# A change to a kernel

A Trainium2 kernel in Tile for eight cores. Each change is traced through the code before it is run; then its result is given, and at the end why.

## The inputs

From the reference program:

~~~python
kernel_name = 'mk_conv_seq_d2_conv_nchw64_d6ac4a'
~~~

The reference program's inputs, by name, type and shape, before any split over the cores:

~~~text
x: bfloat16 [8, 64, 256, 256]
L0_conv_gauss_kernel: bfloat16 [9, 9]
L0_conv_w1: bfloat16 [64, 32]
L0_conv_b1: bfloat16 [32]
L0_conv_w2: bfloat16 [32, 1]
L0_conv_b2: bfloat16 [1]
L1_conv_Ws: bfloat16 [9, 64]
L1_conv_bs: bfloat16 [9]
L1_conv_W1: bfloat16 [12, 64]
L1_conv_b1: bfloat16 [12]
L1_conv_W2: bfloat16 [576, 12]
L1_conv_b2: bfloat16 [576]
L1_conv_std_ch: bfloat16 [576]
L1_conv_Wc: bfloat16 [64, 64, 3, 3]
L1_conv_bc: bfloat16 [64]
~~~

## The kernel

This version passes the check below.

~~~python
import numpy as np
import ml_dtypes
import concourse.bass as bass
import concourse.tile as tile
from concourse import mybir
from concourse.libnrt import (
    PhysicalAddress,
    get_dma_mask_from_physical,
    logical_to_physical_core_id,
)
BF = mybir.dt.bfloat16
F32 = mybir.dt.float32
ALU = mybir.AluOpType
ACT = mybir.ActivationFunctionType
PSUM = bass.MemoryType.PSUM
C = 64
H = 256
W = 256
HID = 32
STD_SPATIAL = 1.4142135623730951 / 3
NBAND = 16
NUNIT = 33
GROUPS = [2, 2, 4, 6, 6, 6, 7]
PIECES = [2] * 14 + [1] * 4
POOL_BLOCKS = 16
ON_ACT = (1, 3, 4)
SLOT_MODE = "ADPDPDPDA"
LOAD_AHEAD = 14
NX, NY = 17, 5
def input_shard_spec():
    return {"x": (("core_a", "core_b", "hbm"), None, None, None)}
class _InOrder:
    def __init__(self, tc, engine):
        self._tc, self._engine = tc, engine
    def __getattr__(self, name):
        call = getattr(self._engine, name)
        def pinned(*a, **k):
            return self._tc.keep_in_program_order(call(*a, **k))
        return pinned
def _constants():
    p = np.arange(128)
    ident = np.eye(128)
    ones_row = np.zeros((128, 127))
    ones_row[:, 63] = 1.0
    sw = np.zeros((128, 124))
    for q in range(2):
        for s in range(2):
            base = 64 * q + 32 * s
            sw[base : base + 9, 60 + 2 * q + s] = 1.0 / 8.0
    rb = np.zeros((128, 16 * 128))
    for ug in range(16):
        for q in range(2):
            for s in range(2):
                c0 = ug * 128 + 64 * q + 32 * s
                rb[4 * ug + 2 * q + s, c0 : c0 + 32] = 1.0
    tapmask = np.zeros((128, 9))
    for t in range(9):
        tapmask[p % 32 == t, t] = 1.0
    bfc = np.concatenate([ident, ones_row, sw, rb], axis=1)
    avg = np.zeros((128, 128))
    avg[p[:, None] % 64 == p[None, :] % 64] = 0.5
    fc = np.concatenate([avg, tapmask], axis=1)
    return bfc.astype(ml_dtypes.bfloat16), fc.astype(np.float32)
def kernel(tc: tile.TileContext, ins: dict, outs: list) -> None:
    nc = tc.nc
    V, S, G, PE, SP = nc.vector, nc.scalar, nc.gpsimd, nc.tensor, nc.sync
    x = ins["x"]
    out = outs[0]
    bfc_np, fc_np = _constants()
    bfc_d = nc.inline_tensor(bfc_np, name="bfc")
    fc_d = nc.inline_tensor(fc_np, name="fc")
    td = nc.dram_tensor("td", [23 * 24], BF)
    a_d = [nc.dram_tensor(f"a_d{g}", [2, 16, 512], BF) for g in range(4)]
    rz_d = [nc.dram_tensor(f"rz_d{i}", [2, 2048], BF) for i in range(NBAND)]
    enh_d = nc.dram_tensor("enh_d", [C, H, W], BF)
    land = nc.dram_tensor("land", [7, C, H * W], BF)
    npiece = len(PIECES)
    with tc.tile_pool(name="const", bufs=1) as cp:
        bfc = cp.tile(list(bfc_np.shape), BF, name="bfc")
        fc = cp.tile(list(fc_np.shape), F32, name="fcc")
        ident = bfc[:, 0:128]
        onesw = bfc[:, 128:255]
        sw = bfc[:, 255:379]
        rb = bfc[:, 379 : 379 + 2048].rearrange("p (g m)->p g m", g=16)
        avg = fc[:, 0:128]
        tapmask = fc[:, 128:137]
        stats = cp.tile([128, 4 * NBAND, 6], F32, name="stats")
        w = {}
        env = locals()
        env["prepare"] = lambda: _prepare(tc, ins, cp, env)
        _stage_a(tc, ins, cp, env)
        with tc.collective(
            replica_groups=[list(range(8))], shared_outs=[land[:, :, :]], sems=npiece
        ) as cc:
            _stage_b(tc, ins, outs, cp, cc, env)
def _prepare(tc, ins, cp, env):
    nc = tc.nc
    V, G, PE = (_InOrder(tc, e) for e in (nc.vector, nc.gpsimd, nc.tensor))
    tapmask, ident = env["tapmask"], env["ident"]
    w = env["w"]
    for name, shape, dt in (
        ("wst", [128, 9], BF), ("bcb", [128, 1], BF), ("bsr", [128, 9], BF), ("wcn", [64, 576], BF),
        ("w1t", [64, 12], BF), ("b1r", [128, 12], BF), ("w2r", [128, 9, 12], BF), ("b2r", [128, 9], BF),
        ("sdr", [128, 9], BF), ("wsb", [128, 64], BF), ("bsc", [128, 1], F32), ("wc", [128, 6, 128], BF),
        ("bct", [128, 1], F32), ("twice", [128, 64], BF), ("wm", [128, 1], F32), ("bsm", [128, 1], F32),
        ("bsd", [128, 9], F32),
    ):
        w[name] = cp.tile(shape, dt, name=name)
    G.dma_start(out=w["bsr"][:], in_=bass.AP(ins["L1_conv_bs"], 0, [[0, 128], [1, 9]]))
    G.dma_start(out=w["wcn"][:], in_=ins["L1_conv_Wc"][:, :, :, :].rearrange("o c y x->o (c y x)"))
    G.dma_start(out=w["w1t"][:], in_=ins["L1_conv_W1"][:, :].rearrange("m c->c m"))
    G.dma_start(out=w["b1r"][:], in_=bass.AP(ins["L1_conv_b1"], 0, [[0, 128], [1, 12]]))
    for s in range(2):
        ps = slice(64 * s, 64 * s + 64)
        G.dma_start(out=w["wst"][ps, :], in_=ins["L1_conv_Ws"][:, :].rearrange("k c->c k"))
        G.dma_start(out=w["bcb"][ps, :], in_=ins["L1_conv_bc"][:].unsqueeze(1))
        G.dma_start(
            out=w["w2r"][ps].rearrange("c t m->c (t m)"),
            in_=ins["L1_conv_W2"][:, :].rearrange("(c t) m->c (t m)", t=9),
        )
        G.dma_start(out=w["b2r"][ps, :], in_=ins["L1_conv_b2"][:].rearrange("(c t)->c t", t=9))
        G.dma_start(out=w["sdr"][ps, :], in_=ins["L1_conv_std_ch"][:].rearrange("(c t)->c t", t=9))
    def layout(ptp):
        wst, wm, wsb, bsr, bsm, bsd, bsc, wcn, wc, bct, bcb, twice = (
            w[k] for k in ("wst", "wm", "wsb", "bsr", "bsm", "bsd", "bsc", "wcn", "wc", "bct", "bcb", "twice")
        )
        V.tensor_copy(bct[:], bcb[:])
        V.reduce_sum(wm[:], wst[:], axis=mybir.AxisListType.X)
        V.tensor_scalar(out=wm[:], in0=wm[:], scalar1=1.0 / 9, scalar2=None, op0=ALU.mult)
        V.memset(wsb[:], 0.0)
        for s in range(2):
            ps = slice(64 * s, 64 * s + 64)
            V.tensor_scalar(
                out=wsb[ps, 32 * s : 32 * s + 9], in0=wst[ps, :],
                scalar1=wm[ps, 0:1], scalar2=None, op0=ALU.subtract,
            )
        V.reduce_sum(bsm[:], bsr[:], axis=mybir.AxisListType.X)
        V.tensor_scalar(out=bsm[:], in0=bsm[:], scalar1=1.0 / 9, scalar2=None, op0=ALU.mult)
        V.tensor_scalar(out=bsd[:], in0=bsr[:], scalar1=bsm[:, 0:1], scalar2=None, op0=ALU.subtract)
        V.tensor_tensor(out=bsd[:], in0=bsd[:], in1=tapmask, op=ALU.mult)
        V.reduce_sum(bsc[:], bsd[:], axis=mybir.AxisListType.X)
        V.tensor_copy(twice[0:64, :], ident[0:64, 0:64])
        V.tensor_copy(twice[64:128, :], ident[64:128, 64:128])
        V.memset(wc[:], 0.0)
        wcv = wcn[:].rearrange("o (c t)->o c t", t=9)
        pw = ptp.tile([128, 14, 64], BF, name="pw", tag="pt")
        for t in range(9):
            for s in range(2):
                PE.transpose(
                    pw[64 * s : 64 * s + 64, t, :], wcv[:, :, t], ident[0:64, 0:64], tile_position=(0, 64 * s)
                )
        V.tensor_copy(wc[64:128, 0:3, 0:64], pw[64:128, 3:6, :])
        V.tensor_copy(wc[0:64, 3:6, 64:128], pw[0:64, 3:6, :])
        V.tensor_copy(wc[0:64, 0:3, 0:64], pw[0:64, 0:3, :])
        V.tensor_copy(wc[64:128, 0:3, 64:128], pw[64:128, 0:3, :])
        V.tensor_copy(wc[0:64, 3:6, 0:64], pw[0:64, 6:9, :])
        V.tensor_copy(wc[64:128, 3:6, 64:128], pw[64:128, 6:9, :])
    return layout
def _stage_a(tc, ins, cp, env):
    nc = tc.nc
    V, S, G, PE = (_InOrder(tc, e) for e in (nc.vector, nc.scalar, nc.gpsimd, nc.tensor))
    SP = _InOrder(tc, nc.sync)
    x = ins["x"]
    bfc, fc, ident, onesw, stats = (env[k] for k in ("bfc", "fc", "ident", "onesw", "stats"))
    td, a_d, rz_d, enh_d = (env[k] for k in ("td", "a_d", "rz_d", "enh_d"))
    with (
        tc.tile_pool(name="a1", bufs=1) as p1,
        tc.tile_pool(name="a2", bufs=2) as p2,
        tc.tile_pool(name="pk", bufs=1, space=PSUM) as pk,
        tc.tile_pool(name="pt", bufs=2, space=PSUM) as ptp,
        tc.tile_pool(name="pl", bufs=4, space=PSUM) as plp,
        tc.tile_pool(name="pz", bufs=1, space=PSUM) as pzp,
    ):
        xs = p1.tile([128, 33, 136, 8], BF, name="xs")
        def load_x(m, queue):
            xr = p2.tile([128, 20, W], BF, name="xr")
            o = 4 if m == 0 else 0
            n = 20 if m in (0, 7) else 16
            r0 = 16 * m
            for b in range(2):
                lo, hi = r0, r0 + 16
                if m == 0 and b == 1:
                    lo -= 4
                if m == 7 and b == 0:
                    hi += 4
                i0 = o - (r0 - lo)
                queue.dma_start(
                    out=xr[64 * b : 64 * b + 64, i0 : i0 + hi - lo, :],
                    in_=x[0, :, b * 128 + lo : b * 128 + hi, :],
                )
            if m == 0:
                G.memset(xr[0:64, 0:4, :], 0.0)
            if m == 7:
                G.memset(xr[64:128, 16:20, :], 0.0)
            return xr, o, n
        chunks = {0: load_x(0, SP), 1: load_x(1, SP)}
        tt = p1.tile([23, 24], BF, name="tt")
        V.memset(tt[:], 1e30)
        G.dma_start(out=tt[7:16, 7:16], in_=ins["L0_conv_gauss_kernel"][:, :])
        G.dma_start(out=td[:].rearrange("(a b)->a b", a=23), in_=tt[:])
        w1b = p1.tile([128, 64], BF, name="w1b")
        V.memset(w1b[:], 0.0)
        w2w = p1.tile([128, 238], BF, name="w2w")
        V.memset(w2w[:], 0.0)
        b1t = p1.tile([128, 1], BF, name="b1t")
        b2t = p1.tile([128, 1], BF, name="b2t")
        for b in range(2):
            S.dma_start(out=w1b[64 * b : 64 * b + 64, 32 * b : 32 * b + 32], in_=ins["L0_conv_w1"][:, :])
        S.dma_start(out=b1t[:], in_=bass.AP(ins["L0_conv_b1"], 0, [[0, 4], [1, 32], [1, 1]]))
        for g in range(4):
            q, b = g // 2, g % 2
            S.dma_start(
                out=w2w[32 * g : 32 * g + 32, 110 + 16 * b + q : 111 + 16 * b + q],
                in_=ins["L0_conv_w2"][:, :],
            )
        S.dma_start(out=b2t[:], in_=bass.AP(ins["L0_conv_b2"], 0, [[0, 128], [1, 1]]))
        SP.dma_start(out=bfc[:], in_=env["bfc_d"][:, :])
        grev = p1.tile([128, 2, 64], BF, name="grev")
        for r in range(8):
            for side, queue in enumerate((G, SP)):
                queue.dma_start(
                    out=grev[:, side, 8 * r : 8 * r + 8],
                    in_=bass.AP(td, 24 * r + 8 * side, [[24, 16], [1, 8], [1, 8]]),
                )
        S.dma_start(out=fc[:], in_=env["fc_d"][:, :])
        b1f = p1.tile([128, 1], F32, name="b1f")
        V.tensor_copy(b1f[:], b1t[:])
        b2f = p1.tile([128, 1], F32, name="b2f")
        V.tensor_scalar(out=b2f[:], in0=b2t[:], scalar1=20.0, scalar2=None, op0=ALU.mult)
        onec = p1.tile([128, 1], F32, name="onec")
        V.memset(onec[:], 1.0)
        gm = p1.tile([128, 2, 64], BF, name="gm")
        V.tensor_copy(gm[:], grev[:, :, ::-1])
        G.memset(xs[:, 0, :, 0:4], 0.0)
        G.memset(xs[:, 32, :, 4:8], 0.0)
        def strips(m):
            xr, o, n = chunks[m]
            d0 = 0 if m == 0 else 16 * m + 4
            v = xr[:, 0:n, 4:252].rearrange("p r (k d)->p k r d", d=8)
            G.tensor_copy(xs[:, 1:32, d0 : d0 + n, :], v)
            G.tensor_copy(xs[:, 0, d0 : d0 + n, 4:8], xr[:, 0:n, 0:4])
            G.tensor_copy(xs[:, 32, d0 : d0 + n, 0:4], xr[:, 0:n, 252:256])
        hss = {}
        def kmap_hidden(g, jj):
            m = 2 * g + jj // 4
            xr, o, n = chunks[m]
            hp = (plp if g == 0 else pk).tile([128, 512], F32, name="hp", tag="lp" if g == 0 else "hp")
            for q in range(2):
                r = o + 4 * (jj % 4) + 2 * q
                PE.matmul(
                    hp[64 * q : 64 * q + 64, :], w1b[:], xr[:, r : r + 2, :],
                    start=True, stop=True, tile_position=(0, 64 * q),
                )
            hs = p2.tile([128, 512], BF, name="hs", bufs=10)
            S.activation(hs[:], hp[:], ACT.Relu, bias=b1f[:, 0:1], scale=1.0)
            hss[(g, jj)] = hs
        def kmap_out(g):
            ksp = pk.tile([128, 128], F32, name="ksp", tag="hp")
            for jj in range(8):
                hs = hss.pop((g, jj))
                for ch in range(4):
                    off = 110 - 32 * ch - 2 * jj
                    PE.matmul(
                        ksp[:], w2w[:, off : off + 128], hs[:, 128 * ch : 128 * ch + 128],
                        start=jj == 0 and ch == 0, stop=jj == 7 and ch == 3,
                    )
            t0 = p1.tile([128, 128], F32, name="t0")
            S.activation(t0[:], ksp[:], ACT.Relu, bias=b2f[:, 0:1], scale=20.0)
            t1 = p1.tile([128, 128], F32, name="t1")
            S.activation(t1[:], t0[:], ACT.Square, bias=onec[:, 0:1], scale=1.0)
            V.reciprocal(t0[:], t1[:])
            at = p1.tile([128, 128], BF, name="at")
            V.tensor_scalar(out=at[:], in0=t0[:], scalar1=-4.5, scalar2=None, op0=ALU.mult)
            SP.dma_start(
                out=a_d[g][:, :, :].rearrange("b j (h n)->h (b j) n", h=4), in_=at[:]
            )
        bts, zps, rzbs, abs_, xts, lps, ts, enhs = ({} for _ in range(8))
        def load_a(i):
            for b in range(2):
                ab = p2.tile([128, 2048], BF, name="ab", bufs=3)
                SP.dma_start(
                    out=ab[:],
                    in_=bass.AP(a_d[i // 4], b * 8192 + (i % 4) * 2048, [[0, 128], [1, 2048]]),
                )
                abs_[(i, b)] = ab
        def exponents(i, b):
            bt = p2.tile([128, 2, 32, 64], BF, name="bt", bufs=4)
            av = abs_.pop((i, b))[:].rearrange("p (r j c)->p j r c", r=8, j=32)
            for side in range(2):
                gv = gm[:, side, :].rearrange("p (r c)->p r c", r=8).unsqueeze(1)
                bv = bt[:, side, :, :].rearrange("p j (r c)->p j r c", r=8)
                split = 32 - POOL_BLOCKS if b == 1 and side == 1 else 32
                for e, lo, hi in ((G, split, 32), (V, 0, split)):
                    if hi > lo:
                        e.tensor_tensor(
                            out=bv[:, lo:hi], in0=av[:, lo:hi],
                            in1=gv.to_broadcast([128, hi - lo, 8, 8]), op=ALU.mult,
                        )
            bts[(i, b)] = bt
        def exps(i, b):
            S.activation(bts[(i, b)][:], bts[(i, b)][:], ACT.Exp)
        def sums(i):
            zp = pzp.tile([64, 64], F32, name="zp")
            zps[i] = zp
            for j in range(32):
                for side in range(2):
                    for b in range(2):
                        PE.matmul(
                            zp[32 * b : 32 * b + 32, :], onesw[:, 63 - j : 95 - j],
                            bts[(i, b)][:, side, j, :],
                            start=(j == 0 and side == 0), stop=(j == 31 and side == 1),
                            tile_position=(0, 32 * b),
                        )
        def inverse_sums(i):
            rz = p2.tile([64, 64], BF, name="rz")
            with nc.allow_low_precision("weights are bf16"):
                V.reciprocal(rz[:], zps.pop(i)[:])
            SP.dma_start(out=rz_d[i][:, :].rearrange("b (j n)->(b j) n", j=32), in_=rz[:])
            rzb = p2.tile([128, 2048], BF, name="rzb")
            for b in range(2):
                SP.dma_start(
                    out=rzb[64 * b : 64 * b + 64, :],
                    in_=bass.AP(rz_d[i], 2048 * b, [[0, 64], [1, 2048]]),
                )
            rzbs[i] = rzb
        CUTS = (0, 7, 14, 21, 27, 33)
        def turn(i, e):
            if e == 0:
                xts[i] = p2.tile([128, 33, 128], BF, name="xt")
            k0, n = CUTS[e], CUTS[e + 1] - CUTS[e]
            pt = ptp.tile([128, 7, 128], BF, name="pt")
            for k in range(n):
                PE.transpose(
                    pt[:, k, :],
                    xs[:, k0 + k, 8 * i : 8 * i + 16, :].rearrange("p r d->p (r d)"),
                    ident,
                )
            if e in ON_ACT:
                S.copy(xts[i][:, k0 : k0 + n, :], pt[:, 0:n, :])
            else:
                V.tensor_copy(xts[i][:, k0 : k0 + n, :], pt[:, 0:n, :])
        def lows(i, cidx):
            lp = plp.tile([128, 512], F32, name="lp")
            lps[(i, cidx)] = lp
            xt = xts[i]
            for jj in range(8):
                j = 8 * cidx + jj
                for side in range(2):
                    for b in range(2):
                        PE.matmul(
                            lp[64 * b : 64 * b + 64, 64 * jj : 64 * jj + 64],
                            xt[:, j + side, 64 * b : 64 * b + 64],
                            bts[(i, b)][:, side, j, :],
                            start=side == 0, stop=side == 1,
                            tile_position=(0, 64 * b),
                        )
        def divide(i, cidx):
            if cidx == 0:
                ts[i] = p2.tile([128, 2048], BF, name="t")
            V.tensor_tensor(
                out=ts[i][:, 512 * cidx : 512 * cidx + 512], in0=lps.pop((i, cidx))[:],
                in1=rzbs[i][:, 512 * cidx : 512 * cidx + 512], op=ALU.mult,
            )
        def add_x(i):
            enh = p2.tile([128, 8, W], BF, name="enh")
            enhs[i] = enh
            ev = enh[:].rearrange("p r (j c)->p j r c", c=8)
            tv = ts.pop(i)[:].rearrange("p (j r c)->p j r c", j=32, r=8)
            for h in range(2):
                G.tensor_tensor(
                    out=ev[:, :, :, 4 * h : 4 * h + 4],
                    in0=tv[:, :, :, 4 * h : 4 * h + 4],
                    in1=xs[:, h : h + 32, 8 * i + 4 : 8 * i + 12, 4 - 4 * h : 8 - 4 * h],
                    op=ALU.add,
                )
        def store(i):
            SP.dma_start(
                out=enh_d[:, :, :].rearrange("c (b r) w->b c (r w)", b=2)[:, :, 2048 * i : 2048 * i + 2048],
                in_=enhs[i][:].rearrange("p r w->p (r w)"),
            )
        def statistics(i):
            ef = enhs.pop(i)[:].rearrange("p r w->p (r w)")
            for q in range(4):
                V.bn_stats(stats[:, 4 * i + q, :], ef[:, 512 * q : 512 * q + 512])
        closing = []
        items = [(g, jj) for g in range(1, 4) for jj in range(8)]
        for jj in range(8):
            kmap_hidden(0, jj)
        strips(0)
        chunks[2] = load_x(2, G)
        kmap_out(0)
        load_a(0)
        load_a(1)
        strips(1)
        chunks[3] = load_x(3, G)
        layout = env["prepare"]()
        for b in range(2):
            exponents(0, b)
            exps(0, b)
        for e in range(5):
            turn(0, e)
        for it in items[:4]:
            kmap_hidden(*it)
        del items[:4]
        sums(0)
        for i in range(NBAND):
            nxt = i + 1 < NBAND
            def hide():
                if items:
                    it = items.pop(0)
                    kmap_hidden(*it)
                    if it[1] == 7:
                        closing.append(it[0])
            for g in closing:
                kmap_out(g)
            closing.clear()
            hide()
            for cidx in range(4):
                lows(i, cidx)
            if nxt:
                exponents(i + 1, 0)
                exps(i + 1, 0)
            inverse_sums(i)
            if nxt:
                exponents(i + 1, 1)
                for e in range(5):
                    turn(i + 1, e)
            hide()
            if i > 0:
                store(i - 1)
            if i + 2 < NBAND:
                load_a(i + 2)
            if nxt:
                exps(i + 1, 1)
            hide()
            if i > 0:
                statistics(i - 1)
            if i == 1:
                layout(ptp)
            for cidx in range(4):
                divide(i, cidx)
            if nxt:
                sums(i + 1)
            add_x(i)
            if i + 2 < 8:
                strips(i + 2)
                if i + 4 < 8:
                    chunks[i + 4] = load_x(i + 4, G)
        store(NBAND - 1)
        statistics(NBAND - 1)
def _stage_b(tc, ins, outs, cp, cc, env):
    nc = tc.nc
    V, S, G, PE, SP = nc.vector, nc.scalar, nc.gpsimd, nc.tensor, nc.sync
    bfc, fc, ident, sw, rb, avg, tapmask, stats = (
        env[k] for k in ("bfc", "fc", "ident", "sw", "rb", "avg", "tapmask", "stats")
    )
    enh_d, land, out = env["enh_d"], env["land"], outs[0]
    npiece = env["npiece"]
    with (
        tc.tile_pool(name="b1", bufs=1) as p1,
        tc.tile_pool(name="bf", bufs=16) as pf,
        tc.tile_pool(name="b2", bufs=3) as p2,
    ):
        w = env["w"]
        wsb, bsc, wc, twice, bct, w1t, b1r, w2r, b2r, sdr = (
            w[k] for k in ("wsb", "bsc", "wc", "twice", "bct", "w1t", "b1r", "w2r", "b2r", "sdr")
        )
        msel = p1.tile([128, 9, 128], BF, name="msel")
        mselp = p1.tile([128, 3, 128], BF, name="mselp")
        rstd = p1.tile([128, 1], F32, name="rstd")
        nb = p1.tile([128, 1], F32, name="nb")
        with tc.tile_pool(name="bs", bufs=1) as q1, tc.tile_pool(name="bsp", bufs=1, space=PSUM) as qp:
            mv = q1.tile([128, 2], F32, name="mv")
            V.bn_aggr(mv[:], stats[:].rearrange("p a b->p (a b)"))
            m2 = q1.tile([128, 2], F32, name="m2")
            V.tensor_copy(m2[:, 0:1], mv[:, 0:1])
            V.tensor_tensor(out=m2[:, 1:2], in0=mv[:, 0:1], in1=mv[:, 0:1], op=ALU.mult)
            V.tensor_tensor(out=m2[:, 1:2], in0=m2[:, 1:2], in1=mv[:, 1:2], op=ALU.add)
            mp = qp.tile([128, 2], F32, name="mp")
            PE.matmul(mp[:], avg, m2[:], start=True, stop=True)
            ms = q1.tile([128, 2], F32, name="ms")
            V.tensor_copy(ms[:], mp[:])
            var = q1.tile([128, 1], F32, name="var")
            V.tensor_tensor(out=var[:], in0=ms[:, 0:1], in1=ms[:, 0:1], op=ALU.mult)
            V.tensor_tensor(out=var[:], in0=ms[:, 1:2], in1=var[:], op=ALU.subtract)
            V.tensor_scalar(out=var[:], in0=var[:], scalar1=0.0, scalar2=1e-5, op0=ALU.max, op1=ALU.add)
            S.activation(var[:], var[:], ACT.Sqrt)
            V.reciprocal(rstd[:], var[:])
            V.tensor_tensor(out=nb[:], in0=ms[:, 0:1], in1=rstd[:], op=ALU.mult)
            pooled = q1.tile([128, 1], F32, name="pooled")
            V.tensor_tensor(out=pooled[:], in0=ms[:, 0:1], in1=rstd[:], op=ALU.mult)
            V.tensor_tensor(out=pooled[:], in0=pooled[:], in1=nb[:], op=ALU.subtract)
            V.tensor_scalar(out=nb[:], in0=nb[:], scalar1=-1.0, scalar2=None, op0=ALU.mult)
            pob = q1.tile([64, 128], BF, name="pob")
            V.tensor_copy(pob[:], pooled[0:64, :].to_broadcast([64, 128]))
            hb = qp.tile([128, 12], F32, name="hb")
            PE.matmul(hb[:], pob[:], w1t[:], start=True, stop=True)
            hv = q1.tile([128, 12], F32, name="hv")
            V.tensor_tensor(out=hv[:], in0=hb[:], in1=b1r[:], op=ALU.add)
            V.tensor_scalar(out=hv[:], in0=hv[:], scalar1=0.0, scalar2=None, op0=ALU.max)
            pr = q1.tile([128, 9, 12], F32, name="pr")
            V.tensor_tensor(out=pr[:], in0=w2r[:], in1=hv[:].unsqueeze(1).to_broadcast([128, 9, 12]), op=ALU.mult)
            cf = q1.tile([128, 9], F32, name="cf")
            V.reduce_sum(cf[:], pr[:], axis=mybir.AxisListType.X)
            V.tensor_tensor(out=cf[:], in0=cf[:], in1=b2r[:], op=ALU.add)
            cm = q1.tile([128, 1], F32, name="cm")
            V.reduce_sum(cm[:], cf[:], axis=mybir.AxisListType.X)
            V.tensor_scalar(out=cm[:], in0=cm[:], scalar1=1.0 / 9, scalar2=None, op0=ALU.mult)
            V.tensor_scalar(out=cf[:], in0=cf[:], scalar1=cm[:, 0:1], scalar2=None, op0=ALU.subtract)
            c2 = q1.tile([128, 9], F32, name="c2")
            V.tensor_tensor(out=c2[:], in0=cf[:], in1=cf[:], op=ALU.mult)
            cv = q1.tile([128, 1], F32, name="cv")
            V.reduce_sum(cv[:], c2[:], axis=mybir.AxisListType.X)
            S.activation(cv[:], cv[:], ACT.Sqrt, scale=1.0 / 8)
            V.tensor_scalar(out=cv[:], in0=cv[:], scalar1=1e-10, scalar2=None, op0=ALU.add)
            V.reciprocal(cv[:], cv[:])
            V.tensor_scalar(out=cf[:], in0=cf[:], scalar1=cv[:, 0:1], scalar2=None, op0=ALU.mult)
            V.tensor_tensor(out=cf[:], in0=cf[:], in1=sdr[:], op=ALU.mult)
            ce = q1.tile([128, 2, 2, 32], BF, name="ce")
            V.memset(ce[:], 0.0)
            for s in range(2):
                ps = slice(64 * s, 64 * s + 64)
                for q in range(2):
                    V.tensor_copy(ce[ps, q, s, 0:9], cf[ps, :])
            ctp = qp.tile([128, 128], BF, name="ctp")
            PE.transpose(ctp[:], ce[:].rearrange("p q s t->p (q s t)"), ident)
            cts = q1.tile([128, 128], BF, name="cts")
            V.tensor_copy(cts[:], ctp[:])
            for t in range(9):
                V.tensor_scalar(
                    out=msel[:, t, :], in0=cts[:], scalar1=tapmask[:, t : t + 1], scalar2=None, op0=ALU.mult
                )
            for q in range(2):
                for s in range(2):
                    V.tensor_copy(ce[:, q, s, 0:9], cf[:])
            ctq = qp.tile([128, 128], BF, name="ctq")
            PE.transpose(ctq[:], ce[:].rearrange("p q s t->p (q s t)"), ident)
            for dx in range(3):
                for e in range(2):
                    V.tensor_scalar(
                        out=mselp[:, dx, 64 * e : 64 * e + 64], in0=ctq[:, 64 * e : 64 * e + 64],
                        scalar1=tapmask[:, 3 * e + dx : 3 * e + dx + 1], scalar2=None, op0=ALU.mult,
                    )
        with (
            tc.tile_pool(name="pm", bufs=2, space=PSUM) as pmp,
            tc.tile_pool(name="ps", bufs=1, space=PSUM) as psp,
            tc.tile_pool(name="pf", bufs=2, space=PSUM) as pfp,
        ):
            G, PE, V, S = (_InOrder(tc, e) for e in (nc.gpsimd, nc.tensor, nc.vector, nc.scalar))
            xbuf = [p1.tile([128, 9, 258], BF, name=f"xu{i}") for i in range(NX)]
            ybuf = [p1.tile([128, 5, 258], BF, name=f"y{i}") for i in range(NY)]
            for i in range(NX):
                G.memset(xbuf[i][:, :, 0:258:257], 0.0)
            for i in range(NY):
                G.memset(ybuf[i][:, :, 0:258:257], 0.0)
            first = np.cumsum([0] + PIECES).tolist()
            piece_of = {u: pi for pi in range(npiece) for u in range(first[pi], first[pi + 1])}
            xu, fs, sfn_of, ys, ots, sps, ssq = {}, {}, {}, {}, {}, {}, {}
            def mm(*a, **k):
                return PE.matmul(*a, **k)
            def load(u):
                last = u == NUNIT - 1
                nr = 3 if last else 9
                xt = xbuf[u % NX]
                xu[u] = xt
                if u == 0:
                    G.memset(xt[:, 0:2, :], 0.0)
                if last:
                    G.memset(xt[:, 0:nr, :], 0.0)
                for s in range(2):
                    lo, hi = 8 * u - 2 + s, 8 * u - 2 + s + nr
                    a, b = max(lo, 0), min(hi, H)
                    SP.dma_start(
                        out=xt[64 * s : 64 * s + 64, a - lo : b - lo, 1:257], in_=enh_d[:, a:b, :]
                    )
            def normalise(u):
                xt = xu[u]
                def norm(ps, r0, r1):
                    V.tensor_scalar(
                        out=xt[ps, r0:r1, 1:257], in0=xt[ps, r0:r1, 1:257],
                        scalar1=rstd[ps, 0:1], scalar2=nb[ps, 0:1], op0=ALU.mult, op1=ALU.add,
                    )
                if u == 0:
                    norm(slice(0, 128), 2, 9)
                    norm(slice(64, 128), 1, 2)
                elif u == NUNIT - 1:
                    norm(slice(0, 128), 0, 1)
                    norm(slice(0, 64), 1, 2)
                else:
                    norm(slice(0, 128), 0, 9)
            def dims(u):
                return (1, 256) if u == NUNIT - 1 else (2, 512)
            def xrows(u, r0, n):
                return xu[u][:, r0 : r0 + 2 * n - 1 : 2, :]
            def filt(u):
                nq, n = dims(u)
                np_ = 64 * nq
                fp = pfp.tile([128, 512], F32, name="fp", tag="fp")
                for q in range(nq):
                    mm(
                        fp[64 * q : 64 * q + 64, 0:n], wsb[:],
                        xrows(u, 4 * q + 1, n // 256)[:, :, 1:257],
                        start=True, stop=True, tile_position=(0, 64 * q),
                    )
                f = pf.tile([128, 512], BF, name="f")
                fs[u] = f
                S.activation(f[0:np_, 0:n], fp[0:np_, 0:n], ACT.Identity, bias=bsc[0:np_, 0:1], scale=1.0)
                sq = p2.tile([128, 512], BF, name="sq", bufs=8)
                S.activation(sq[0:np_, 0:n], fp[0:np_, 0:n], ACT.Square, bias=bsc[0:np_, 0:1], scale=1.0)
                ssq[u] = sq
            def square_sum(us):
                ss = pfp.tile([64, 512], F32, name="ss", tag="fp")
                for ug, u in enumerate(us):
                    nq, n = dims(u)
                    np_ = 64 * nq
                    mm(
                        ss[:, 0:n], sw[0:np_, 60 - 4 * ug : 124 - 4 * ug], ssq.pop(u)[0:np_, 0:n],
                        start=ug == 0, stop=ug == len(us) - 1, tile_position=(0, 0),
                    )
                R = 4 * len(us)
                sd = p1.tile([64, 512], F32, name="sd")
                S.activation(sd[0:R, :], ss[0:R, :], ACT.Sqrt)
                V.tensor_scalar(
                    out=sd[0:R, :], in0=sd[0:R, :], scalar1=1.0 / STD_SPATIAL, scalar2=1e-10 / STD_SPATIAL,
                    op0=ALU.mult, op1=ALU.add,
                )
                rs = p2.tile([64, 512], BF, name="rs", bufs=2)
                with nc.allow_low_precision("bf16 filters"):
                    V.reciprocal(rs[0:R, :], sd[0:R, :])
                for v in us:
                    sfn_of[v] = (rs, R, v - us[0])
            def scale_filters(u):
                nq, n = dims(u)
                np_ = 64 * nq
                rs, R, ug = sfn_of[u]
                rp = pfp.tile([128, 512], F32, name="rp", tag="fp")
                mm(rp[:, 0:n], rb[0:R, ug, :], rs[0:R, 0:n], start=True, stop=True, tile_position=(0, 0))
                f = fs[u]
                V.tensor_tensor(out=f[0:np_, 0:n], in0=f[0:np_, 0:n], in1=rp[0:np_, 0:n], op=ALU.mult)
            SLOTS = [("P", 0, 0), ("P", 0, 1), ("P", 1, 0), ("P", 1, 1), ("P", 2, 0), ("P", 2, 1), ("S", 0), ("S", 1), ("S", 2)]
            def slots_of(u):
                if u < NUNIT - 1:
                    return [(u, k, sl) for k, sl in enumerate(SLOTS)]
                return [(u, k, ("1", k)) for k in range(9)]
            pts = {}
            def spread(slot):
                u, k, sl = slot
                nq, n = dims(u)
                f = fs[u]
                mp = pmp.tile([128, 2, 512], F32, name="mp")
                if sl[0] == "P":
                    dx, q = sl[1:]
                    for s in range(2):
                        p0 = 64 * q + 32 * s
                        mm(mp[:, s, :], mselp[p0 : p0 + 32, dx, :], f[p0 : p0 + 32, :],
                           start=True, stop=True, tile_position=(p0, 0))
                    xv = xu[u][:, 4 * q : 4 * q + 4, dx : dx + 256].rearrange("p (a s) w->p s a w", s=2)
                    n0 = 2
                else:
                    t = 6 + sl[1] if sl[0] == "S" else sl[1]
                    for q in range(nq):
                        mm(mp[:, q, 0:n], msel[64 * q : 64 * q + 64, t, :], f[64 * q : 64 * q + 64, 0:n],
                           start=True, stop=True, tile_position=(64 * q, 0))
                    dy, dx = t // 3, t % 3
                    xv = xrows(u, dy, nq * n // 256)[:, :, dx : dx + 256].rearrange("p (q a) w->p q a w", q=nq)
                    n0 = nq
                pt = p2.tile([128, 2, 512], BF, name="pt", bufs=8)
                pts[(u, k)] = pt
                def pv(ap):
                    return ap[:, 0:n0, 0:n].rearrange("p q (a w)->p q a w", w=256)
                mode = SLOT_MODE[k]
                if mode == "D":
                    V.tensor_tensor(out=pv(pt), in0=pv(mp), in1=xv, op=ALU.mult)
                else:
                    mt = p2.tile([128, 2, 512], BF, name="mt", bufs=5)
                    S.copy(mt[:, 0:n0, 0:n], mp[:, 0:n0, 0:n])
                    if mode == "P":
                        G.tensor_tensor(out=pv(pt), in0=pv(mt), in1=xv, op=ALU.mult)
                    else:
                        return lambda: V.tensor_tensor(out=pv(pt), in0=pv(mt), in1=xv, op=ALU.mult)
            def add_up(slot):
                u, k, sl = slot
                nq, n = dims(u)
                order = orders[u]
                if k == order[0]:
                    sps[u] = psp.tile([128, 2, 512], F32, name="sp")
                sp, pt = sps[u], pts.pop((u, k))
                if sl[0] == "P":
                    q = sl[2]
                    mine = [j for j in order if SLOTS[j][0] == "S" or SLOTS[j][2] == q]
                    for s in range(2):
                        mm(sp[64 * s : 64 * s + 64, q, :], twice[:], pt[:, s, :],
                           start=k == mine[0], stop=k == mine[-1], tile_position=(0, 64 * s))
                else:
                    for q in range(nq):
                        mine = [j for j in order if sl[0] == "1" or SLOTS[j][0] == "S" or SLOTS[j][2] == q]
                        mm(sp[:, q, 0:n], ident, pt[:, q, 0:n], start=k == mine[0], stop=k == mine[-1])
                if k == order[-1]:
                    leaky(u)
            def leaky(u):
                nq, n = dims(u)
                sp = sps.pop(u)
                y = ybuf[u % NY]
                ys[u] = y
                sb = p2.tile([128, 2, 512], BF, name="sb", bufs=2)
                S.copy(sb[:, 0:nq, 0:n], sp[:, 0:nq, 0:n])
                lk = p2.tile([128, 2, 512], BF, name="lk", bufs=2)
                V.tensor_scalar(
                    out=lk[:, 0:nq, 0:n], in0=sb[:, 0:nq, 0:n], scalar1=0.1, scalar2=None, op0=ALU.mult
                )
                npair = 4 if nq == 2 else 1
                V.tensor_tensor(
                    out=y[:, 0:npair, 1:257],
                    in0=sb[:, 0:nq, 0:n].rearrange("p q (a w)->p (q a) w", w=256),
                    in1=lk[:, 0:nq, 0:n].rearrange("p q (a w)->p (q a) w", w=256), op=ALU.max,
                )
                if u == 0:
                    V.memset(y[0:64, 0, :], 0.0)
                if u == NUNIT - 1:
                    V.memset(y[64:128, 0, :], 0.0)
                if u > 0:
                    V.tensor_copy(ys[u - 1][:, 4, :], y[:, 0, :])
            convs = {}
            def conv(u, h, e):
                pi = piece_of[u]
                if u == first[pi] and h == 0 and e == 0:
                    ots[pi] = p2.tile([128, 8, 256], BF, name="ot")
                y = ys[u]
                if e == 0:
                    convs[(u, h)] = pfp.tile([128, 2, 256], F32, name="cp", tag="fp")
                c_ = convs[(u, h)]
                for kx in range(3):
                    mm(
                        c_[:], wc[:, 3 * e + kx, :], y[:, 2 * h + e : 2 * h + e + 2, kx : kx + 256],
                        start=e == 0 and kx == 0, stop=e == 1 and kx == 2,
                    )
                if e == 0:
                    return
                ot = ots[pi]
                a = 4 * (u - first[pi]) + 2 * h
                ct = p2.tile([128, 2, 256], BF, name="ct")
                S.activation(ct[:], c_[:], ACT.Identity, bias=bct[:, 0:1], scale=1.0)
                G.tensor_tensor(
                    out=ot[:, a : a + 2, :], in0=ct[:], in1=xrows(u, 4 * h + 2, 2)[:, :, 1:257], op=ALU.add
                )
                if h == 1 and u == first[pi + 1] - 1:
                    ship(pi)
            def ship(pi):
                r0, r1 = 8 * first[pi], 8 * first[pi + 1]
                npair = (r1 - r0) // 2
                ot = ots.pop(pi)
                for arm in tc.SwitchCoreId([mybir.EngineType.Pool, mybir.EngineType.SP], n=128):
                    lg = arm.logical
                    r = lg % 8
                    if r == 0:
                        if pi == 0:
                            cc.wait_entry_barrier(synchronizes=[land[:, :, :]])
                        for s in range(2):
                            SP.dma_start(
                                out=out[0, :, r0:r1, :].rearrange("c (a b) w->b c a w", b=2)[s],
                                in_=ot[64 * s : 64 * s + 64, 0:npair, :],
                            )
                        v = land[:, :, W * r0 : W * r1]
                        cc.wait_inc(cc.sems[pi], 3 * 16 + 4 * 8, acquire=[v])
                        SP.dma_start(
                            out=out[1:8].rearrange("r c h w->(r c) (h w)")[:, W * r0 : W * r1],
                            in_=v.rearrange("r c n->(r c) n"),
                        )
                    else:
                        dst = logical_to_physical_core_id(lg - r, arm.node_id_4, trn_type="TRN2")
                        pa = PhysicalAddress.from_phys(dst)
                        cc.remote_dma(
                            land[r - 1, :, W * r0 : W * r1].rearrange("c (a b w)->b c a w", b=2, w=W),
                            ot[:, 0:npair, :].rearrange("p a w->p (a w)"),
                            remote_sem=cc.sems[pi],
                            pid=pa.pnc,
                            routing_id=pa.rid,
                            dma_engine_mask=get_dma_mask_from_physical(int(arm) % 128, dst),
                        )
            groups, u0 = [], 0
            for g in GROUPS:
                groups.append(list(range(u0, u0 + g)))
                u0 += g
            assert u0 == NUNIT
            for u in range(min(NUNIT, LOAD_AHEAD)):
                load(u)
            for u in groups[0]:
                normalise(u)
                filt(u)
            square_sum(groups[0])
            scale_filters(0)
            queue = []
            group_of = {u: gi for gi, g in enumerate(groups) for u in g}
            nfilt = len(groups[0])
            def window(u):
                nonlocal nfilt
                if u + LOAD_AHEAD < NUNIT:
                    load(u + LOAD_AHEAD)
                gi = group_of[u]
                g = groups[gi]
                todo, closes = [], False
                if gi + 1 < len(groups):
                    nx = groups[gi + 1]
                    k = u - g[0] + 1
                    goal = nx[0] + (len(nx) if k >= len(g) - 1 else -(-len(nx) * k // (len(g) - 1)))
                    todo = list(range(nfilt, max(goal, nfilt)))
                    nfilt = max(goal, nfilt)
                    closes = bool(todo) and nfilt == nx[0] + len(nx)
                for v in todo:
                    normalise(v)
                later = u + 1 < NUNIT and sfn_of.get(u + 1) is None
                if u + 1 < NUNIT and not later:
                    queue.append((1, lambda: scale_filters(u + 1)))
                convq = [(v, h, e) for v, h in ((u - 2, 1), (u - 1, 0)) if v >= 0 for e in range(2)]
                work = [(1, lambda v=v: filt(v)) for v in todo]
                for it in convq:
                    if work:
                        queue.append(work.pop(0))
                    queue.append((3, lambda it=it: conv(*it)))
                queue.extend(work)
                if closes:
                    queue.append((len(nx), lambda: square_sum(nx)))
                if later:
                    queue.append((1, lambda: scale_filters(u + 1)))
            def take(batches_left):
                goal = sum(wt for wt, _ in queue) / max(1, batches_left)
                got = 0
                while queue and got + queue[0][0] / 2 <= goal + 0.01:
                    wt, f = queue.pop(0)
                    got += wt
                    f()
            def drain():
                while queue:
                    queue.pop(0)[1]()
            allslots = [s for u in range(NUNIT) for s in slots_of(u)]
            batches = [allslots[i : i + 2] for i in range(0, len(allslots), 2)]
            due = {}
            for b, batch in enumerate(batches):
                for u, k, _ in batch:
                    due[(u, k)] = b + (2 if SLOT_MODE[k] == "P" else 1)
            orders = {u: sorted(range(9), key=lambda k: (due[(u, k)], k)) for u in range(NUNIT)}
            started = -1
            waiting = []
            for b, batch in enumerate(batches):
                products = []
                for slot in batch:
                    u = slot[0]
                    if u > started:
                        drain()
                        started = u
                        window(u)
                    products.append(spread(slot))
                    waiting.append((due[slot[:2]], slot))
                for product in products:
                    if product is not None:
                        product()
                ready = [w for w in waiting if w[0] <= b]
                waiting = [w for w in waiting if w[0] > b]
                older = min((w[1][0] for w in ready), default=0)
                for w in ready:
                    if w[1][0] == older:
                        add_up(w[1])
                take((9 * (u + 1) - 2 * b) // 2)
                for w in ready:
                    if w[1][0] != older:
                        add_up(w[1])
            for w in waiting:
                add_up(w[1])
            drain()
            for e in range(2):
                conv(NUNIT - 2, 1, e)
~~~

## The check

Each version is built for the chip and then run in the instruction-level simulator with its race detector on. The run must end, and the outputs must be finite and agree with the reference within bounds. A version can fail by a data race, a semaphore race, a deadlock, NaN or inf, wrong values, a read of memory that it has not written, or a refusal by the build. The simulator fills memory that was never written with NaN and refuses most reads of bytes that still belong to an earlier tile. Tile gives a tile its slot at its first write; tiles of one tag take their slots in the order in which the code first writes them, while other ready work may be reordered; a deadlock over slots is found when the kernel is built.

## Change 1, to the kernel above

~~~diff
--- before.py
+++ after.py
@@ -40,8 +40,9 @@
 def _constants():
     p = np.arange(128)
     ident = np.eye(128)
-    ones_row = np.zeros((128, 127))
+    ones_row = np.zeros((128, 159))
     ones_row[:, 63] = 1.0
+    ones_row[:, 95] = 1.0
     sw = np.zeros((128, 124))
     for q in range(2):
         for s in range(2):
@@ -79,9 +80,9 @@
         bfc = cp.tile(list(bfc_np.shape), BF, name="bfc")
         fc = cp.tile(list(fc_np.shape), F32, name="fcc")
         ident = bfc[:, 0:128]
-        onesw = bfc[:, 128:255]
-        sw = bfc[:, 255:379]
-        rb = bfc[:, 379 : 379 + 2048].rearrange("p (g m)->p g m", g=16)
+        onesw = bfc[:, 128:287]
+        sw = bfc[:, 287:411]
+        rb = bfc[:, 411 : 411 + 2048].rearrange("p (g m)->p g m", g=16)
         avg = fc[:, 0:128]
         tapmask = fc[:, 128:137]
         stats = cp.tile([128, 4 * NBAND, 6], F32, name="stats")
@@ -251,7 +252,7 @@
                     hp[64 * q : 64 * q + 64, :], w1b[:], xr[:, r : r + 2, :],
                     start=True, stop=True, tile_position=(0, 64 * q),
                 )
-            hs = p2.tile([128, 512], BF, name="hs", bufs=10)
+            hs = p2.tile([128, 512], BF, name="hs", bufs=9)
             S.activation(hs[:], hp[:], ACT.Relu, bias=b1f[:, 0:1], scale=1.0)
             hss[(g, jj)] = hs
         def kmap_out(g):
@@ -284,7 +285,7 @@
                 )
                 abs_[(i, b)] = ab
         def exponents(i, b):
-            bt = p2.tile([128, 2, 32, 64], BF, name="bt", bufs=4)
+            bt = p2.tile([128, 2, 32, 64], BF, name="bt", bufs=5)
             av = abs_.pop((i, b))[:].rearrange("p (r j c)->p j r c", r=8, j=32)
             for side in range(2):
                 gv = gm[:, side, :].rearrange("p (r c)->p r c", r=8).unsqueeze(1)
@@ -300,22 +301,25 @@
         def exps(i, b):
             S.activation(bts[(i, b)][:], bts[(i, b)][:], ACT.Exp)
         def sums(i):
-            zp = pzp.tile([64, 64], F32, name="zp")
+            zp = pzp.tile([128, 64], F32, name="zp")
             zps[i] = zp
             for j in range(32):
                 for side in range(2):
                     for b in range(2):
                         PE.matmul(
-                            zp[32 * b : 32 * b + 32, :], onesw[:, 63 - j : 95 - j],
+                            zp[64 * b : 64 * b + 64, :], onesw[:, 63 - j : 127 - j],
                             bts[(i, b)][:, side, j, :],
                             start=(j == 0 and side == 0), stop=(j == 31 and side == 1),
-                            tile_position=(0, 32 * b),
+                            tile_position=(0, 64 * b),
                         )
         def inverse_sums(i):
-            rz = p2.tile([64, 64], BF, name="rz")
+            rz = p2.tile([128, 64], BF, name="rz")
             with nc.allow_low_precision("weights are bf16"):
                 V.reciprocal(rz[:], zps.pop(i)[:])
-            SP.dma_start(out=rz_d[i][:, :].rearrange("b (j n)->(b j) n", j=32), in_=rz[:])
+            for b in range(2):
+                SP.dma_start(
+                    out=rz_d[i][b, :].rearrange("(j n)->j n", j=32), in_=rz[64 * b : 64 * b + 32, :]
+                )
             rzb = p2.tile([128, 2048], BF, name="rzb")
             for b in range(2):
                 SP.dma_start(
@@ -397,6 +401,7 @@
         for b in range(2):
             exponents(0, b)
             exps(0, b)
+        exponents(1, 0)
         for e in range(5):
             turn(0, e)
         for it in items[:4]:
@@ -415,23 +420,28 @@
                 kmap_out(g)
             closing.clear()
             hide()
-            for cidx in range(4):
-                lows(i, cidx)
             if nxt:
-                exponents(i + 1, 0)
                 exps(i + 1, 0)
+                exponents(i + 1, 1)
+                turn(i + 1, 0)
+                turn(i + 1, 1)
+            lows(i, 0)
+            lows(i, 1)
+            if nxt:
+                turn(i + 1, 2)
             inverse_sums(i)
+            lows(i, 2)
+            lows(i, 3)
             if nxt:
-                exponents(i + 1, 1)
-                for e in range(5):
-                    turn(i + 1, e)
-            hide()
+                turn(i + 1, 3)
+                turn(i + 1, 4)
+                exps(i + 1, 1)
             if i > 0:
                 store(i - 1)
+            hide()
             if i + 2 < NBAND:
                 load_a(i + 2)
-            if nxt:
-                exps(i + 1, 1)
+                exponents(i + 2, 0)
             hide()
             if i > 0:
                 statistics(i - 1)
@@ -809,19 +819,16 @@
                 for v in todo:
                     normalise(v)
                 later = u + 1 < NUNIT and sfn_of.get(u + 1) is None
+                work = []
                 if u + 1 < NUNIT and not later:
-                    queue.append((1, lambda: scale_filters(u + 1)))
-                convq = [(v, h, e) for v, h in ((u - 2, 1), (u - 1, 0)) if v >= 0 for e in range(2)]
-                work = [(1, lambda v=v: filt(v)) for v in todo]
-                for it in convq:
-                    if work:
-                        queue.append(work.pop(0))
-                    queue.append((3, lambda it=it: conv(*it)))
-                queue.extend(work)
+                    work.append((1, lambda: scale_filters(u + 1)))
+                work += [(1, lambda v=v: filt(v)) for v in todo]
                 if closes:
-                    queue.append((len(nx), lambda: square_sum(nx)))
+                    work.append((len(nx), lambda: square_sum(nx)))
                 if later:
-                    queue.append((1, lambda: scale_filters(u + 1)))
+                    work.append((1, lambda: scale_filters(u + 1)))
+                convs_ = [(3, lambda it=(v, h, e): conv(*it)) for v, h in ((u - 2, 1), (u - 1, 0)) if v >= 0 for e in range(2)]
+                queue.extend(convs_[:1] + work + convs_[1:])
             def take(batches_left):
                 goal = sum(wt for wt, _ in queue) / max(1, batches_left)
                 got = 0
~~~

### Trace

1. Hunks in order.
 - `_constants`: `ones_row` goes from 127 to 159 columns, with a second one at column 95.
 - `kernel`: the slice of `bfc` for `onesw` widens by 32 columns, and those for `sw` and `rb` move by 32 columns.
 - `kmap_hidden`: tag `hs` in pool `a2` goes from 10 slots to 9.
 - `exponents`: tag `bt` goes from 4 slots to 5.
 - `sums`/`inverse_sums`: `zp` and `rz` get 128 partitions, tiles sit at columns 0 and 64, and the store to `rz_d` becomes two DMAs.
 - Before the band loop: an added `exponents(1, 0)`.
 - Band loop: `exps`, `exponents`, `turn`, `lows`, `inverse_sums` and `hide` are reordered; `exponents(i + 2, 0)` is issued at the end of band i.
 - `window` in stage b: the order of `queue` changes to one conv, all work, then the remaining convs.

2. Constant columns. The widths are 128 + 159 + 124 + 2048 = 2459. `onesw` is 128:287, `sw` is 287:411, and `rb` starts at 411 and ends at 2459. All agree.

3. The sums. With `onesw[:, 63 - j : 127 - j]`, j=0 reads columns 63..126, with ones at m=0 and m=32. j=31 reads 32..95, with ones at m=31 and m=63. A middle j=16 gives m=16 and m=48. Columns stay below 159. Row m=j of each half holds the sum for block j, and rows 32..63 repeat it, so the reciprocal over 128 rows meets no zero. The stores take `rz[64 * b : 64 * b + 32, :]`, 32 rows of 64, into the 2048 elements of `rz_d[i][b]`. The two `start=True` matmuls write quadrants 0-1 and 2-3. The Trainium skill's PSUM page clears bits by bank and written quadrant, so the halves do not disturb each other. Closed.

4. SBUF space in stage a, per partition, padded to 32 bytes.
 - `const`: 4928 + 576 + 1536 + 3584 for the `w` tiles = 10624.
 - `a1`: `xs` 71808 plus small tiles 2624 = 74432.
 - `a2`: xr 20480, hs 9216, ab 12288, bt 40960, rz 256, rzb 8192, xt 16896, t 8192, enh 8192 = 124672.
 - The total is 209728, against about 208 KiB on the skill's SBUF page. It fits by about 3,100 bytes.

 PSUM is pk 1 + pt 2 + pl 4 + pz 1 = 8 banks, unchanged.

5. `bt` with 5 slots. Before the loop (0,0), (0,1) and (1,0) are written. In band 0, (1,1) is the fourth and (2,0) the fifth. In band 1, (2,1) needs the slot of (0,0), whose last reader is `lows(0, 3)`, earlier in the code. In general `exponents(i+1, 1)` and `exponents(i+2, 0)` take slots of band i-1 or older, or a free one. Closed.

6. `ab` with 3 slots. `load_a(0)` and `load_a(1)` write four tiles; the fourth waits for `exponents(0, 0)`, which needs only the first. Later, `load_a(i + 2)` comes after `exponents(i + 1, 1)` has read the last older tile. `exponents(i + 2, 0)` follows its own load. Closed.

7. `hs` with 9 slots. How many are alive at once? The lines are `hs = p2.tile([128, 512], BF, name="hs", bufs=9)`, written by `S.activation(hs[:], hp[:], ...)`, and read only by `kmap_out` through `hss.pop((g, jj))`. Group 0 is written eight times and then consumed by `kmap_out(0)`. Before the loop, `items[:4]` write (1,0)..(1,3). Each band calls `hide()` three times:
 - Band 0: (1,4), (1,5), (1,6). Seven tiles of group 1 live.
 - Band 1, first `hide`: (1,7), eight live, and `closing.append(1)`.
 - Band 1, second `hide`: (2,0), nine live.
 - Band 1, third `hide`: (2,1), a tenth.

 `kmap_out(1)` runs only at the top of band 2, from `for g in closing:`. So the tenth tile is first written before any reader of group 1 appears in the code. The passing value 10 matches this count exactly.

8. Can the tenth write merely wait for `kmap_out(1)` to run first? Its activation on S needs a slot, and the first slots to come free are those of group 1, read by the matmuls into `ksp`. `ksp` is `pk.tile([128, 128], F32, name="ksp", tag="hp")`, and `pk` has `bufs=1`. For g>0, `hp` uses the same pool and tag: `(plp if g == 0 else pk).tile(... tag="lp" if g == 0 else "hp")`. The `hp` of (2,1) is written before `ksp` on PE, which `_InOrder` keeps in program order. It is released only when its reader, the very activation that waits for an `hs` slot, has run.

9. The cycle therefore closes: hs(2,1) waits for a slot of group 1; that slot waits for the `ksp` matmuls; `ksp` waits for the one `hp` slot; that slot waits for the activation into hs(2,1). The pinned S order also puts everything later on S behind it. No other reader of group 1's tiles exists, and `hide` has no condition other than `items` being non-empty; 24 items less 4 less 6 leaves items after band 1. The finding holds on every schedule.

10. The remaining band-loop moves. `turn(i + 1, 0)` writes `xt` over band i-1's slot, whose readers are the `lows(i - 1, ...)`, issued earlier. `pt` is copied out after each turn. `lows(i, 0..3)` take the four `lp` slots, freed by the `divide` of band i-1. `inverse_sums(i)` between the lows reads `zp` finished by `sums(i)`, and the next `sums` comes later. These close.

11. Stage b queue. `convs_[:1] + work + convs_[1:]` leaves one `cp` held while `rp`, `fp` or `ss` pass through the second slot of tag `fp`. Each of those is evacuated by its own S or V reader before the next is written, and none reads `cp`. `square_sum` still precedes the later `scale_filters`. The lambdas bind `it` by default argument. The first conv, (u-2, 1, 0), reads rows 2 and 3 of its own y only. No fault here.

12. Weighing. Space fits, the wider sums give right values, and the new `bt` and `ab` orders close. The `hs` count of ten live tiles against nine slots, tied to the single `hp` slot, is a certain slot cycle and would be met while the kernel is built, before any value exists. The forecast is a deadlock.

Verdict before the run: it deadlocks (chance of passing: 3 in 100).

### Result

The version deadlocked.

~~~text
concourse.bass_interp.DeadlockException: Deadlock detected!
Tile hs_1074 (needed by I-1075, InstActivation from kernel.py::38) is waiting for a slot of tag 'hs' (without tag= or offset=, a tile's tag is its name) of pool 'a2' (bufs=9); all of that tag's slots are held by hs_1062, hs_364, hs_369, hs_374, hs_379, hs_513, hs_707, hs_719, hs_867.
Tile ksp_1262 (needed by I-1263, InstMatmult from kernel.py::38) is waiting for a slot of tag 'hp' of pool 'pk' (bufs=1); all of that tag's slots are held by hp_1071.
If the tiles on a line above must be live at the same time, raise bufs= for their tag or give some of them another tag.
Core 0, ins I-1264, InstMatmult from kernel.py::38 deadlocked waiting for instruction I-1263, InstMatmult from kernel.py::38 to start in instruction I-1264
Core 0, ins I-1265, InstMatmult from kernel.py::38 deadlocked waiting for instruction I-1264, InstMatmult from kernel.py::38 to start in instruction I-1265
Core 0, ins I-1273, InstMatmult from kernel.py::38 deadlocked waiting for instruction I-1272, InstMatmult from concourse/kernels/
~~~

## Trying a fix

Steps 7 to 9 found this: hs_1074 is tile (2,1), the tenth live against bufs=9, and hp_1071 is the single hp slot that ksp_1262 awaits. A repair must supply a tenth slot; restoring bufs=10 leaves the reordered bands and five bt slots alone.

~~~diff
--- before.py
+++ after.py
@@ -253,5 +253,5 @@
                     start=True, stop=True, tile_position=(0, 64 * q),
                 )
-            hs = p2.tile([128, 512], BF, name="hs", bufs=9)
+            hs = p2.tile([128, 512], BF, name="hs", bufs=10)
             S.activation(hs[:], hp[:], ACT.Relu, bias=b1f[:, 0:1], scale=1.0)
             hss[(g, jj)] = hs
~~~

Ten slots hold eight tiles of group 1 plus (2,0) and (2,1), until kmap_out(1) frees eight at the top of band 2; later groups peak at eight. Space rises by 1024 bytes to 210752, leaving about 2,100 of about 208 KiB. The bt, xr and ab slots then wait only on earlier readers, apart from the fourth ab tile, which waits for `exponents(0, 0)` as in step 6. In window(1) the first conv weighs too much for the first take, so leaky(0) precedes it. The close space total is the main risk. Chance of passing: 88 in 100.

The patched version passed the check.

The run confirms that a tenth `hs` slot cures the cycle, and that the reordered bands, the five `bt` slots, the wider sums and the new `window` queue pass beside it in the simulator; no run took those hunks one at a time, and the patched version was not run on a chip. It adds no order beyond the need. It gives up the one `hs` slot that the change had saved. The try says that a repair must supply a tenth slot, which is too strong. A call of `kmap_out(1)` in band 1, after (1,7) and before the third `hide()`, would also put the readers of group 1 before the tenth write; that was not run.

## Why change 1 failed

Tiles that must live at the same time need that many slots, since a slot frees only after its tile's last reader. The message gives the same advice. Tiles of one tag take their slots in the order in which the code first writes them, so `ksp` cannot take the `hp` slot before the `hp` of (2,1), and this, like the pinned PE order of step 8, keeps the cycle from being reordered away. The kernel before the change has the same `hide()` and `kmap_out` order and was protected by its ten slots.

On a chip. The build stops while the instructions are being ordered, so no program exists and nothing reaches a chip.

The trace in hindsight. Steps 7 to 9 decided it, and they hold: 4 + 3 + 3 = 10 tiles, and 14 items left after band 1.

Step 11 is false at u=1: "The first conv, (u-2, 1, 0), reads rows 2 and 3". There v = -1 is filtered out, so the first conv is (0, 0, 0), reading rows 0 and 1. Its closing still stands. Neither case reads row 4. In batch 4 the goal of `take` is 7/5, too little for this conv's 3/2, and in batch 5 `add_up` runs `leaky(0)`, which writes rows 0 and 1, before `take`.

Step 10 is likewise false at band 0: there is no earlier `divide`, and the `lp` slots are freed by the Relu activations that read the `hp` tiles of group 0. Its closing stands too, since those activations come earlier in the code.

The patched version keeps every other edit of the change, so its run agrees with the closings of steps 2 to 6, 10 and 11 in the simulator. No second fault showed.

Step 1 puts `exponents(i + 2, 0)` at the end of band i. It stands right after `load_a(i + 2)`, before the third `hide()`, the statistics, the divides, `sums(i + 1)` and `add_x(i)`. The closings of steps 5 and 6 do not turn on this.

To carry over. When `bufs` of a tag is lowered in a kernel pinned to program order, count the tiles that are live at each write, across loop trips. Where they outnumber the slots, check whether the reader that would free one itself waits for the waiting writer, through the pinned order of an engine or, as here, through a slot of another tag whose tile that writer has still to read.
